# A change to a kernel

A Trainium2 kernel in Tile for eight cores. Each change is traced through the code before it is run; then its result is given, and at the end why.

## The kernel

This version passes the check below.

~~~python
import concourse.bass as bass
import concourse.tile as tile
from concourse import mybir
from concourse.masks import make_identity
BF = mybir.dt.bfloat16
F32 = mybir.dt.float32
ALU = mybir.AluOpType
ACTF = mybir.ActivationFunctionType
P = 128
C = 512
D = 256
DH = 512
EPS = 1e-5
LAG = 2
def input_shard_spec() -> dict[str, tuple]:
    return {
        "x": (("core_a", "core_b", "hbm"), None, None),
        "adj": (("core_a", "core_b", "hbm"), None, None),
    }
def kernel(tc: tile.TileContext, ins: dict, outs: list) -> None:
    nc = tc.nc
    out = outs[0][:]
    x, adj = ins["x"][:], ins["adj"][:]
    V, S, G, T = nc.vector, nc.scalar, nc.gpsimd, nc.tensor
    with (
        tc.sbuf_pool(name="const", bufs=1) as cst,
        tc.sbuf_pool(name="work", bufs=2) as wk,
        tc.sbuf_pool(name="small", bufs=2) as sml,
        tc.psum_pool(name="ps", bufs=8) as ps,
    ):
        def bank(name):
            return ps.tile([P, 512], F32, tag="bank", name=name)
        def bank2(name):
            return ps.tile([P, 512], F32, tag="bank", name=name).rearrange("p (b d) -> p b d", b=2)
        def bankT(name):
            return ps.tile([P, 2, C], BF, tag="bank", name=name)
        warm = cst.tile([P, 512], BF, name="warm")
        V.memset(warm[:], 0.0)
        ident = cst.tile([P, P], BF, name="ident")
        make_identity(nc, ident[:])
        ones = cst.tile([P, P], BF, name="ones")
        V.memset(ones[:], 1.0)
        inv = cst.tile([P, P], BF, name="inv")
        V.memset(inv[:], 1.0 / DH)
        nhalf = cst.tile([P, 4], F32, name="nhalf")
        V.memset(nhalf[:], -0.5)
        A, X = [], []
        for g in range(2):
            A.append(wk.tile([P, 4, C], BF, tag="A", name=f"A{g}"))
            X.append(wk.tile([P, 4, D], BF, tag="X", name=f"X{g}"))
        av = [adj[g].rearrange("(b p) e -> p b e", p=P) for g in range(2)]
        xv = [x[g].rearrange("(b p) e -> p b e", p=P) for g in range(2)]
        for h in range(2):
            eng = nc.sync if h == 0 else nc.scalar
            eng.dma_start(out=A[0][:, 2 * h : 2 * h + 2, :], in_=av[0][:, 2 * h : 2 * h + 2, :])
        nc.sync.dma_start(out=X[0][:], in_=xv[0])
        w1r = cst.tile([P, 4, D], BF, name="w1r")
        w2r = cst.tile([P, 2, DH], BF, name="w2r")
        nc.sync.dma_start(out=w1r[:], in_=ins["L0_gnn_W1"][:].rearrange("(b p) d -> p b d", p=P))
        nc.sync.dma_start(out=A[1][:], in_=av[1])
        vrow = cst.tile([12, P], BF, name="vrow")
        for i, nm in enumerate(("L0_gnn_b1", "L0_gnn_gamma", "L0_gnn_beta")):
            nc.gpsimd.dma_start(out=vrow[4 * i : 4 * i + 4, :], in_=ins[nm][:].rearrange("(b p) -> b p", p=P))
        nc.sync.dma_start(out=w2r[:], in_=ins["L0_gnn_W2"][:].rearrange("(b p) d -> p b d", p=P))
        nc.sync.dma_start(out=X[1][:], in_=xv[1])
        b2B = cst.tile([P, D], BF, name="b2B")
        nc.gpsimd.dma_start(out=b2B[:], in_=ins["L0_gnn_b2"][:].partition_broadcast(P))
        wkt = cst.tile([P, 3, 2, D], BF, name="wkt")
        for k in range(3):
            nc.sync.dma_start(out=wkt[:, k, :, :], in_=ins["L1_gnn_Wk"][k].rearrange("(b p) d -> p b d", p=P))
        wv = cst.tile([P, 2, D], BF, name="wv")
        nc.sync.dma_start(out=wv[:], in_=ins["L1_gnn_Wv"][:].rearrange("(b p) d -> p b d", p=P))
        awB = cst.tile([P, 2, D], BF, name="awB")
        nc.gpsimd.dma_start(
            out=awB[:], in_=ins["L1_gnn_aw"][:].rearrange("(k d) o -> k (d o)", k=2).partition_broadcast(P)
        )
        bvB = cst.tile([P, D], BF, name="bvB")
        nc.gpsimd.dma_start(out=bvB[:], in_=ins["L1_gnn_bv"][:].partition_broadcast(P))
        abB = cst.tile([P, 1], BF, name="abB")
        nc.gpsimd.dma_start(out=abB[:], in_=ins["L1_gnn_ab"][:].partition_broadcast(P))
        bk = cst.tile([3, D], BF, name="bk")
        nc.gpsimd.dma_start(out=bk[:], in_=ins["L1_gnn_bk"][:])
        pw = bank("pwarm")
        for i in range(8):
            T.matmul(pw[:], warm[:, 0:P], warm[:], start=True, stop=True)
        vcol = cst.tile([P, 12], F32, name="vcol")
        w1t = cst.tile([P, 2, DH], BF, name="w1t")
        wc = cst.tile([P, 4, D], BF, name="wc")
        wcm = cst.tile([P, 2, D], F32, name="wcm")
        def weights_a():
            pv = ps.tile([P, 12], BF, tag="bank", name="pv")
            T.transpose(pv[:], vrow[:], ident[:12, :12])
            V.tensor_copy(vcol[:], pv[:])
            p1 = ps.tile([P, 2, DH], BF, tag="bank", name="pw1")
            for db in range(2):
                for hb in range(4):
                    T.transpose(
                        p1[:, db, hb * P : (hb + 1) * P], w1r[:, hb, db * P : (db + 1) * P], ident[:]
                    )
            S.copy(w1t[:], p1[:])
        def weights_b():
            w2t = cst.tile([P, 4, D], BF, name="w2t")
            p2 = ps.tile([P, 4, D], BF, tag="bank", name="pw2")
            for hb in range(4):
                for ob in range(2):
                    T.transpose(
                        p2[:, hb, ob * P : (ob + 1) * P], w2r[:, ob, hb * P : (hb + 1) * P], ident[:]
                    )
            S.copy(w2t[:], p2[:])
            wg = cst.tile([P, 4, D], BF, name="wg")
            for hb in range(4):
                V.tensor_scalar(wg[:, hb, :], w2t[:, hb, :], vcol[:, 4 + hb : 5 + hb], None, ALU.mult)
            pm = bank2("pm")
            for hb in range(4):
                T.matmul(pm[:, 0, :], inv[:], wg[:, hb, :], start=hb == 0, stop=hb == 3)
            betaB = cst.tile([P, 4, P], BF, name="betaB")
            for hb in range(4):
                V.tensor_scalar(betaB[:, hb, :], ones[:], vcol[:, 8 + hb : 9 + hb], None, ALU.mult)
            for hb in range(4):
                T.matmul(pm[:, 1, :], betaB[:, hb, :], w2t[:, hb, :], start=hb == 0, stop=hb == 3)
            S.copy(wcm[:], pm[:])
            V.tensor_tensor(wc[:], wg[:], wcm[:, 0, :].unsqueeze(1).to_broadcast([P, 4, D]), ALU.subtract)
        vj = cst.tile([P, 2], BF, name="vj")
        viB = cst.tile([P, 2, P], BF, name="viB")
        cc = cst.tile([P, 1], F32, name="cc")
        def weights_c():
            vf = cst.tile([P, 2, 2], F32, name="vf")
            junk = cst.tile([P, D], BF, name="junk")
            for k in range(2):
                for db in range(2):
                    V.scalar_tensor_tensor(
                        junk[:], wv[:, db, :], 1.0, awB[:, k, :], ALU.mult, ALU.mult,
                        accum_out=vf[:, k, db : db + 1],
                    )
            V.tensor_copy(vj[:], vf[:, 0, :])
            for db in range(2):
                V.tensor_scalar(viB[:, db, :], ones[:], vf[:, 1, db : db + 1], None, ALU.mult)
            aws = cst.tile([P, D], F32, name="aws")
            V.tensor_tensor(aws[:], awB[:, 0, :], awB[:, 1, :], ALU.add)
            cc0 = cst.tile([P, 1], F32, name="cc0")
            V.scalar_tensor_tensor(junk[:], aws[:], 1.0, bvB[:], ALU.mult, ALU.mult, accum_out=cc0[:])
            V.tensor_tensor(cc[:], cc0[:], abB[:], ALU.add)
        every = cst.tile([P, 8, 2, 4, D], BF, name="every")
        NPC = 8
        def rstd_of(var_ap, name, n=4):
            ve = sml.tile([P, n], F32, name=name + "e")
            V.tensor_scalar(ve[:], var_ap, 0.0, EPS, ALU.max, ALU.add)
            r = sml.tile([P, n], F32, name=name + "r")
            G.tensor_tensor(r[:], ve[:], nhalf[:, 0:n], ALU.pow)
            return r
        def row_broadcast(col, name):
            dg = wk.tile([P, 4, P], BF, tag="dg", name=name + "dg")
            for cb in range(4):
                V.tensor_scalar(dg[:, cb, :], ident[:], col[:, cb : cb + 1], None, ALU.mult)
            pb = bank(name + "ps")
            T.matmul(pb[:], ones[:], dg[:].rearrange("p b c -> p (b c)"), start=True, stop=True)
            r = wk.tile([P, C], BF, tag="rb", name=name)
            S.copy(r[:], pb[:])
            return r
        def graph(g, send):
            a, xt = A[g], X[g]
            H = wk.tile([P, 4, C], BF, name="H")
            for h in range(2):
                V.tensor_scalar(H[:, 2 * h : 2 * h + 2, :], a[:, 2 * h : 2 * h + 2, :], 0.0, None, ALU.not_equal)
            AT = wk.tile([P, 4, C], BF, name="AT")
            for h in range(2):
                pt = bankT("pt")
                for e in range(2):
                    eb = 2 * h + e
                    for cb in range(4):
                        T.transpose(pt[:, e, cb * P : (cb + 1) * P], a[:, cb, eb * P : (eb + 1) * P], ident[:])
                S.copy(AT[:, 2 * h : 2 * h + 2, :], pt[:])
            x2 = wk.tile([P, 4, D], BF, name="x2")
            xb = wk.tile([P, 4, D], BF, name="xb")
            G.tensor_tensor(x2[:], xt[:], xt[:], ALU.add)
            G.tensor_tensor(xb[:], x2[:], b2B[:].unsqueeze(1).to_broadcast([P, 4, D]), ALU.add)
            pd = ps.tile([P, 4], F32, tag="bank", name="pdeg")
            for eb in range(4):
                for cb in range(4):
                    T.matmul(
                        pd[:, eb : eb + 1], H[:, cb, eb * P : (eb + 1) * P], ones[:, 0:1],
                        start=cb == 0, stop=cb == 3,
                    )
            be0 = sml.tile([P, 4], F32, name="be0")
            V.tensor_scalar(be0[:], pd[:], 1.0, None, ALU.max)
            be = sml.tile([P, 4], F32, name="be")
            V.reciprocal(be[:], be0[:])
            wd = sml.tile([P, 4], BF, name="wd")
            V.tensor_tensor(wd[:], AT[:, :, 0], be0[:], ALU.mult)
            HT = wk.tile([P, 4, C], BF, name="HT")
            for eb in range(4):
                V.tensor_scalar(HT[:, eb, :], AT[:, eb, :], 0.0, be[:, eb : eb + 1], ALU.not_equal, ALU.mult)
            yield
            P1 = wk.tile([P, 4, D], BF, name="P1")
            for h in range(2):
                p = bank2("p1")
                for k in range(2):
                    eb = 2 * h + k
                    for cb in range(4):
                        T.matmul(
                            p[:, k, :], H[:, cb, eb * P : (eb + 1) * P], xt[:, cb, :], start=cb == 0, stop=cb == 3
                        )
                S.copy(P1[:, 2 * h : 2 * h + 2, :], p[:])
            pn = ps.tile([P, 4], F32, tag="bank", name="pnode")
            for cb in range(4):
                for eb in range(4):
                    T.matmul(
                        pn[:, cb : cb + 1], HT[:, eb, cb * P : (cb + 1) * P], wd[:, eb : eb + 1],
                        start=eb == 0, stop=eb == 3,
                    )
            dn0 = sml.tile([P, 4], F32, name="dn0")
            V.tensor_scalar(dn0[:], pn[:], 1.2e-38, None, ALU.max)
            dn1 = sml.tile([P, 4], F32, name="dn1")
            V.reciprocal(dn1[:], dn0[:])
            dn = sml.tile([P, 4], F32, name="dn")
            V.scalar_tensor_tensor(dn[:], pn[:], 0.0, dn1[:], ALU.is_gt, ALU.mult)
            dB = row_broadcast(dn, "dB")
            for h in range(2):
                sl = slice(2 * h, 2 * h + 2)
                V.tensor_tensor(HT[:, sl, :], HT[:, sl, :], dB[:].unsqueeze(1).to_broadcast([P, 2, C]), ALU.mult)
            yield
            P2 = wk.tile([P, 2, C], BF, name="P2")
            for db in range(2):
                p = bank("p2")
                for eb in range(4):
                    T.matmul(p[:], P1[:, eb, db * P : (db + 1) * P], HT[:, eb, :], start=eb == 0, stop=eb == 3)
                S.copy(P2[:, db, :], p[:])
            if g == 0:
                weights_a()
            yield
            rT = wk.tile([P, 4, C], BF, name="rT")
            sq = wk.tile([P, 4, C], BF, name="sq")
            for hb in range(4):
                p = bank("p3")
                for db in range(2):
                    T.matmul(p[:], w1t[:, db, hb * P : (hb + 1) * P], P2[:, db, :], start=db == 0, stop=db == 1)
                S.activation(rT[:, hb, :], p[:], ACTF.Relu, bias=vcol[:, hb : hb + 1])
                V.tensor_tensor(sq[:, hb, :], rT[:, hb, :], rT[:, hb, :], ALU.mult)
            if g == 0:
                weights_b()
            yield
            pst = ps.tile([P, 8], F32, tag="bank", name="pst")
            for src, off in ((rT, 0), (sq, 4)):
                for cb in range(4):
                    for hb in range(4):
                        T.matmul(
                            pst[:, off + cb : off + cb + 1], src[:, hb, cb * P : (cb + 1) * P], inv[:, 0:1],
                            start=hb == 0, stop=hb == 3,
                        )
            st = sml.tile([P, 8], F32, name="st")
            V.tensor_copy(st[:], pst[:])
            mm = sml.tile([P, 4], F32, name="mm")
            V.tensor_tensor(mm[:], st[:, 0:4], st[:, 0:4], ALU.mult)
            var = sml.tile([P, 4], F32, name="var")
            V.tensor_tensor(var[:], st[:, 4:8], mm[:], ALU.subtract)
            rs = rstd_of(var[:], "rs")
            hw = wk.tile([P, 4, D], BF, name="hw")
            for h in range(2):
                p = bank2("p4")
                for k in range(2):
                    cb = 2 * h + k
                    for hb in range(4):
                        T.matmul(
                            p[:, k, :], rT[:, hb, cb * P : (cb + 1) * P], wc[:, hb, :], start=hb == 0, stop=hb == 3
                        )
                for k in range(2):
                    cb = 2 * h + k
                    V.scalar_tensor_tensor(
                        hw[:, cb, :], p[:, k, :], rs[:, cb : cb + 1], wcm[:, 1, :], ALU.mult, ALU.add
                    )
            yield
            m2 = wk.tile([P, 4, D], BF, name="m2")
            for h in range(2):
                p = bank2("p5")
                for k in range(2):
                    eb = 2 * h + k
                    for cb in range(4):
                        T.matmul(
                            p[:, k, :], H[:, cb, eb * P : (eb + 1) * P], hw[:, cb, :], start=cb == 0, stop=cb == 3
                        )
                S.copy(m2[:, 2 * h : 2 * h + 2, :], p[:])
            if g == 0:
                weights_c()
            yield
            s6 = sml.tile([P, 4, 6], F32, name="s6")
            mv = sml.tile([P, 4, 2], F32, name="mv")
            x1 = wk.tile([P, 4, D], BF, name="x1")
            pt = bankT("px")
            for h in range(2):
                p = bank2("p6")
                for k in range(2):
                    cb = 2 * h + k
                    T.matmul(p[:, k, :], ident[:], xb[:, cb, :], start=True, stop=False)
                    for eb in range(4):
                        T.matmul(
                            p[:, k, :], HT[:, eb, cb * P : (cb + 1) * P], m2[:, eb, :], start=False, stop=eb == 3
                        )
                for k in range(2):
                    cb = 2 * h + k
                    V.bn_stats(s6[:, cb, :], p[:, k, :])
                    V.bn_aggr(mv[:, cb, :], s6[:, cb, :])
                r1 = rstd_of(mv[:, 2 * h : 2 * h + 2, 1], "r1", 2)
                nm = sml.tile([P, 2], F32, name="nm")
                V.scalar_tensor_tensor(nm[:], mv[:, 2 * h : 2 * h + 2, 0], -1.0, r1[:], ALU.mult, ALU.mult)
                for k in range(2):
                    cb = 2 * h + k
                    S.activation(
                        x1[:, cb, :], p[:, k, :], ACTF.Identity, bias=nm[:, k : k + 1], scale=r1[:, k : k + 1]
                    )
                for k in range(2):
                    cb = 2 * h + k
                    for db in range(2):
                        T.transpose(pt[:, db, cb * P : (cb + 1) * P], x1[:, cb, db * P : (db + 1) * P], ident[:])
            x1T = wk.tile([P, 2, C], BF, name="x1T")
            V.tensor_copy(x1T[:], pt[:])
            yield
            pj = ps.tile([P, 4], F32, tag="bank", name="pj")
            for cb in range(4):
                for db in range(2):
                    T.matmul(
                        pj[:, cb : cb + 1], x1T[:, db, cb * P : (cb + 1) * P], vj[:, db : db + 1],
                        start=db == 0, stop=db == 1,
                    )
            sj = sml.tile([P, 4], F32, name="sj")
            V.tensor_scalar(sj[:], pj[:], cc[:], None, ALU.add)
            sj2 = sml.tile([P, 4], F32, name="sj2")
            V.tensor_scalar(sj2[:], pj[:], cc[:], 0.2, ALU.add, ALU.mult)
            pi = bank("pi")
            for db in range(2):
                T.matmul(pi[:], viB[:, db, :], x1T[:, db, :], start=db == 0, stop=db == 1)
            ex = wk.tile([P, 4, C], BF, name="ex")
            ey = wk.tile([P, 4, C], BF, name="ey")
            for h in range(2):
                for k in range(2):
                    jb = 2 * h + k
                    S.activation(ex[:, jb, :], pi[:], ACTF.Exp, bias=sj[:, jb : jb + 1])
                    S.activation(ey[:, jb, :], pi[:], ACTF.Exp, bias=sj2[:, jb : jb + 1], scale=0.2)
                sl = slice(2 * h, 2 * h + 2)
                V.tensor_tensor(ex[:, sl, :], ex[:, sl, :], ey[:, sl, :], ALU.max)
                V.tensor_tensor(ex[:, sl, :], ex[:, sl, :], AT[:, sl, :], ALU.mult)
            U2 = wk.tile([P, 4, D], BF, name="U2")
            for h in range(2):
                p = bank2("p7")
                for k in range(2):
                    cb = 2 * h + k
                    for db in range(2):
                        T.matmul(
                            p[:, k, :], x1T[:, db, cb * P : (cb + 1) * P], wkt[:, 2, db, :],
                            start=db == 0, stop=db == 1,
                        )
                S.copy(U2[:, 2 * h : 2 * h + 2, :], p[:])
            yield
            prs = ps.tile([P, 4], F32, tag="bank", name="prs")
            for ib in range(4):
                for jb in range(4):
                    T.matmul(
                        prs[:, ib : ib + 1], ex[:, jb, ib * P : (ib + 1) * P], ones[:, 0:1],
                        start=jb == 0, stop=jb == 3,
                    )
            q0 = sml.tile([P, 4], F32, name="q0")
            V.tensor_scalar(q0[:], prs[:], 1e-12, None, ALU.add)
            q = sml.tile([P, 4], F32, name="q")
            V.reciprocal(q[:], q0[:])
            qB = row_broadcast(q, "qB")
            for h in range(2):
                sl = slice(2 * h, 2 * h + 2)
                V.tensor_tensor(ex[:, sl, :], ex[:, sl, :], qB[:].unsqueeze(1).to_broadcast([P, 2, C]), ALU.mult)
            yield
            Z = wk.tile([P, 4, D], BF, name="Z")
            for h in range(2):
                p = bank2("p8")
                for k in range(2):
                    ib = 2 * h + k
                    sl = slice(ib * P, (ib + 1) * P)
                    for db in range(2):
                        T.matmul(p[:, k, :], x1T[:, db, sl], wkt[:, 1, db, :], start=db == 0, stop=False)
                    for jb in range(4):
                        T.matmul(p[:, k, :], ex[:, jb, sl], U2[:, jb, :], start=False, stop=jb == 3)
                S.copy(Z[:, 2 * h : 2 * h + 2, :], p[:])
            yield
            for h in range(2):
                p = bank2("p9")
                s7 = sml.tile([P, 2, 6], F32, name="s7")
                mv2 = sml.tile([P, 2, 2], F32, name="mv2")
                t2 = wk.tile([P, 2, D], BF, name="t2")
                for k in range(2):
                    ib = 2 * h + k
                    sl = slice(ib * P, (ib + 1) * P)
                    for db in range(2):
                        T.matmul(p[:, k, :], x1T[:, db, sl], wkt[:, 0, db, :], start=db == 0, stop=False)
                    T.matmul(p[:, k, :], ones[0:3, :], bk[:], start=False, stop=False)
                    for jb in range(4):
                        T.matmul(p[:, k, :], ex[:, jb, sl], Z[:, jb, :], start=False, stop=jb == 3)
                V.scalar_tensor_tensor(t2[:], p[:], 0.0, x1[:, 2 * h : 2 * h + 2, :], ALU.max, ALU.add)
                for k in range(2):
                    V.bn_stats(s7[:, k, :], t2[:, k, :])
                    V.bn_aggr(mv2[:, k, :], s7[:, k, :])
                r2 = rstd_of(mv2[:, :, 1], "r2", 2)
                for k in range(2):
                    o = wk.tile([P, D], BF, bufs=8, name="o")
                    V.tensor_scalar(
                        o[:], t2[:, k, :], mv2[:, k, 0:1], r2[:, k : k + 1], ALU.subtract, ALU.mult
                    )
                    send(g, 2 * h + k, o)
            yield
        with tc.collective(replica_groups=[list(range(8))], shared_outs=[every[:]], sems=NPC) as cc_:
            def send(g, ib, o):
                k = 4 * g + ib
                inc = cc_.remote_dma_broadcast_einops(
                    every[:, :, g, ib, :], o[:], remote_sem=cc_.sems[k], repeat="R p c -> S p R c"
                )
                cc_.wait_inc(cc_.sems[k], inc, acquire=[every[:, :, g, ib, :]])
                dst = out.rearrange("(r g) (b p) d -> p r g b d", g=2, p=P)[:, :, g, ib, :]
                nc.sync.dma_start(out=dst, in_=every[:, :, g, ib, :])
            lag = LAG
            gs = [graph(0, send), graph(1, send)]
            live = [True, True]
            step = 0
            while any(live):
                for g in range(2):
                    if live[g] and step >= lag * g:
                        try:
                            next(gs[g])
                        except StopIteration:
                            live[g] = False
                step += 1
~~~

## The check

Each version is built for the chip and then run in the instruction-level simulator with its race detector on. The run must end, and the outputs must be finite and agree with the reference within bounds. A version can fail by a data race, a semaphore race, a deadlock, NaN or inf, wrong values, a read of memory that it has not written, or a refusal by the build. The simulator fills memory that was never written with NaN and refuses most reads of bytes that still belong to an earlier tile. Tile gives a tile its slot at its first write; tiles of one tag take their slots in the order in which the code first writes them, while other ready work may be reordered; a deadlock over slots is found when the kernel is built.

## Change 1, to the kernel above

~~~diff
--- before.py
+++ after.py
@@ -1,6 +1,7 @@
 import concourse.bass as bass
 import concourse.tile as tile
 from concourse import mybir
+from concourse.libnrt import PhysicalAddress, get_dma_mask_from_physical, logical_to_physical_core_id
 from concourse.masks import make_identity
 BF = mybir.dt.bfloat16
 F32 = mybir.dt.float32
@@ -42,8 +43,12 @@
         V.memset(ones[:], 1.0)
         inv = cst.tile([P, P], BF, name="inv")
         V.memset(inv[:], 1.0 / DH)
-        nhalf = cst.tile([P, 4], F32, name="nhalf")
-        V.memset(nhalf[:], -0.5)
+        zcol = cst.tile([P, 1], F32, name="zcol")
+        V.memset(zcol[:], 1.0)
+        S.activation(zcol[:], zcol[:], ACTF.Ln)
+        S.activation(zcol[:], zcol[:], ACTF.Exp)
+        ident2 = cst.tile([P, P], BF, name="ident2")
+        V.tensor_scalar(ident2[:], ident[:], 2.0, None, ALU.mult)
         A, X = [], []
         for g in range(2):
             A.append(wk.tile([P, 4, C], BF, tag="A", name=f"A{g}"))
@@ -60,26 +65,30 @@
         nc.sync.dma_start(out=A[1][:], in_=av[1])
         vrow = cst.tile([12, P], BF, name="vrow")
         for i, nm in enumerate(("L0_gnn_b1", "L0_gnn_gamma", "L0_gnn_beta")):
-            nc.gpsimd.dma_start(out=vrow[4 * i : 4 * i + 4, :], in_=ins[nm][:].rearrange("(b p) -> b p", p=P))
+            nc.sync.dma_start(out=vrow[4 * i : 4 * i + 4, :], in_=ins[nm][:].rearrange("(b p) -> b p", p=P))
         nc.sync.dma_start(out=w2r[:], in_=ins["L0_gnn_W2"][:].rearrange("(b p) d -> p b d", p=P))
         nc.sync.dma_start(out=X[1][:], in_=xv[1])
         b2B = cst.tile([P, D], BF, name="b2B")
-        nc.gpsimd.dma_start(out=b2B[:], in_=ins["L0_gnn_b2"][:].partition_broadcast(P))
-        wkt = cst.tile([P, 3, 2, D], BF, name="wkt")
-        for k in range(3):
-            nc.sync.dma_start(out=wkt[:, k, :, :], in_=ins["L1_gnn_Wk"][k].rearrange("(b p) d -> p b d", p=P))
+        nc.sync.dma_start(out=b2B[:], in_=ins["L0_gnn_b2"][:].partition_broadcast(P))
+        b2h = cst.tile([P, D], BF, name="b2h")
+        V.tensor_scalar(b2h[:], b2B[:], 0.5, None, ALU.mult)
+        w0 = cst.tile([P, 2, D], BF, name="w0")
+        w12 = cst.tile([P, 2, 2, D], BF, name="w12")
+        nc.sync.dma_start(out=w0[:], in_=ins["L1_gnn_Wk"][0].rearrange("(b p) d -> p b d", p=P))
+        for k in range(2):
+            nc.sync.dma_start(out=w12[:, :, k, :], in_=ins["L1_gnn_Wk"][k + 1].rearrange("(b p) d -> p b d", p=P))
         wv = cst.tile([P, 2, D], BF, name="wv")
         nc.sync.dma_start(out=wv[:], in_=ins["L1_gnn_Wv"][:].rearrange("(b p) d -> p b d", p=P))
         awB = cst.tile([P, 2, D], BF, name="awB")
-        nc.gpsimd.dma_start(
+        nc.sync.dma_start(
             out=awB[:], in_=ins["L1_gnn_aw"][:].rearrange("(k d) o -> k (d o)", k=2).partition_broadcast(P)
         )
         bvB = cst.tile([P, D], BF, name="bvB")
-        nc.gpsimd.dma_start(out=bvB[:], in_=ins["L1_gnn_bv"][:].partition_broadcast(P))
+        nc.sync.dma_start(out=bvB[:], in_=ins["L1_gnn_bv"][:].partition_broadcast(P))
         abB = cst.tile([P, 1], BF, name="abB")
-        nc.gpsimd.dma_start(out=abB[:], in_=ins["L1_gnn_ab"][:].partition_broadcast(P))
+        nc.sync.dma_start(out=abB[:], in_=ins["L1_gnn_ab"][:].partition_broadcast(P))
         bk = cst.tile([3, D], BF, name="bk")
-        nc.gpsimd.dma_start(out=bk[:], in_=ins["L1_gnn_bk"][:])
+        nc.sync.dma_start(out=bk[:], in_=ins["L1_gnn_bk"][:])
         pw = bank("pwarm")
         for i in range(8):
             T.matmul(pw[:], warm[:, 0:P], warm[:], start=True, stop=True)
@@ -140,13 +149,15 @@
             cc0 = cst.tile([P, 1], F32, name="cc0")
             V.scalar_tensor_tensor(junk[:], aws[:], 1.0, bvB[:], ALU.mult, ALU.mult, accum_out=cc0[:])
             V.tensor_tensor(cc[:], cc0[:], abB[:], ALU.add)
-        every = cst.tile([P, 8, 2, 4, D], BF, name="every")
+        every = cst.tile([P, 7, 2, 4, D], BF, name="every")
         NPC = 8
         def rstd_of(var_ap, name, n=4):
             ve = sml.tile([P, n], F32, name=name + "e")
             V.tensor_scalar(ve[:], var_ap, 0.0, EPS, ALU.max, ALU.add)
+            ln = sml.tile([P, n], F32, name=name + "l")
+            S.activation(ln[:], ve[:], ACTF.Ln)
             r = sml.tile([P, n], F32, name=name + "r")
-            G.tensor_tensor(r[:], ve[:], nhalf[:, 0:n], ALU.pow)
+            S.activation(r[:], ln[:], ACTF.Exp, scale=-0.5)
             return r
         def row_broadcast(col, name):
             dg = wk.tile([P, 4, P], BF, tag="dg", name=name + "dg")
@@ -162,18 +173,6 @@
             H = wk.tile([P, 4, C], BF, name="H")
             for h in range(2):
                 V.tensor_scalar(H[:, 2 * h : 2 * h + 2, :], a[:, 2 * h : 2 * h + 2, :], 0.0, None, ALU.not_equal)
-            AT = wk.tile([P, 4, C], BF, name="AT")
-            for h in range(2):
-                pt = bankT("pt")
-                for e in range(2):
-                    eb = 2 * h + e
-                    for cb in range(4):
-                        T.transpose(pt[:, e, cb * P : (cb + 1) * P], a[:, cb, eb * P : (eb + 1) * P], ident[:])
-                S.copy(AT[:, 2 * h : 2 * h + 2, :], pt[:])
-            x2 = wk.tile([P, 4, D], BF, name="x2")
-            xb = wk.tile([P, 4, D], BF, name="xb")
-            G.tensor_tensor(x2[:], xt[:], xt[:], ALU.add)
-            G.tensor_tensor(xb[:], x2[:], b2B[:].unsqueeze(1).to_broadcast([P, 4, D]), ALU.add)
             pd = ps.tile([P, 4], F32, tag="bank", name="pdeg")
             for eb in range(4):
                 for cb in range(4):
@@ -181,6 +180,18 @@
                         pd[:, eb : eb + 1], H[:, cb, eb * P : (eb + 1) * P], ones[:, 0:1],
                         start=cb == 0, stop=cb == 3,
                     )
+            AT = wk.tile([P, 4, C], BF, name="AT")
+            pts = []
+            for h in range(2):
+                pt = ps.tile([P, 4, 2 * P], BF, tag="bank", name="pt")
+                pts.append(pt)
+                for e in range(4):
+                    for c in range(2):
+                        cb = 2 * h + c
+                        T.transpose(pt[:, e, c * P : (c + 1) * P], a[:, cb, e * P : (e + 1) * P], ident[:])
+                S.copy(AT[:, :, h * 2 * P : (h + 1) * 2 * P], pt[:])
+            xb = wk.tile([P, 4, D], BF, name="xb")
+            G.tensor_tensor(xb[:], xt[:], b2h[:].unsqueeze(1).to_broadcast([P, 4, D]), ALU.add)
             be0 = sml.tile([P, 4], F32, name="be0")
             V.tensor_scalar(be0[:], pd[:], 1.0, None, ALU.max)
             be = sml.tile([P, 4], F32, name="be")
@@ -215,16 +226,17 @@
             dn = sml.tile([P, 4], F32, name="dn")
             V.scalar_tensor_tensor(dn[:], pn[:], 0.0, dn1[:], ALU.is_gt, ALU.mult)
             dB = row_broadcast(dn, "dB")
+            HT2 = wk.tile([P, 4, C], BF, name="HT2")
             for h in range(2):
                 sl = slice(2 * h, 2 * h + 2)
-                V.tensor_tensor(HT[:, sl, :], HT[:, sl, :], dB[:].unsqueeze(1).to_broadcast([P, 2, C]), ALU.mult)
+                G.tensor_tensor(HT2[:, sl, :], HT[:, sl, :], dB[:].unsqueeze(1).to_broadcast([P, 2, C]), ALU.mult)
             yield
             P2 = wk.tile([P, 2, C], BF, name="P2")
             for db in range(2):
                 p = bank("p2")
                 for eb in range(4):
                     T.matmul(p[:], P1[:, eb, db * P : (db + 1) * P], HT[:, eb, :], start=eb == 0, stop=eb == 3)
-                S.copy(P2[:, db, :], p[:])
+                V.tensor_tensor(P2[:, db, :], p[:], dB[:], ALU.mult)
             if g == 0:
                 weights_a()
             yield
@@ -290,10 +302,10 @@
                 p = bank2("p6")
                 for k in range(2):
                     cb = 2 * h + k
-                    T.matmul(p[:, k, :], ident[:], xb[:, cb, :], start=True, stop=False)
+                    T.matmul(p[:, k, :], ident2[:], xb[:, cb, :], start=True, stop=False)
                     for eb in range(4):
                         T.matmul(
-                            p[:, k, :], HT[:, eb, cb * P : (cb + 1) * P], m2[:, eb, :], start=False, stop=eb == 3
+                            p[:, k, :], HT2[:, eb, cb * P : (cb + 1) * P], m2[:, eb, :], start=False, stop=eb == 3
                         )
                 for k in range(2):
                     cb = 2 * h + k
@@ -338,17 +350,15 @@
                 sl = slice(2 * h, 2 * h + 2)
                 V.tensor_tensor(ex[:, sl, :], ex[:, sl, :], ey[:, sl, :], ALU.max)
                 V.tensor_tensor(ex[:, sl, :], ex[:, sl, :], AT[:, sl, :], ALU.mult)
-            U2 = wk.tile([P, 4, D], BF, name="U2")
-            for h in range(2):
-                p = bank2("p7")
-                for k in range(2):
-                    cb = 2 * h + k
-                    for db in range(2):
-                        T.matmul(
-                            p[:, k, :], x1T[:, db, cb * P : (cb + 1) * P], wkt[:, 2, db, :],
-                            start=db == 0, stop=db == 1,
-                        )
-                S.copy(U2[:, 2 * h : 2 * h + 2, :], p[:])
+            UA = wk.tile([P, 4, 2 * D], BF, name="UA")
+            for cb in range(4):
+                p = bank("p7")
+                for db in range(2):
+                    T.matmul(
+                        p[:], x1T[:, db, cb * P : (cb + 1) * P], w12[:, db, :, :].rearrange("p k d -> p (k d)"),
+                        start=db == 0, stop=db == 1,
+                    )
+                S.copy(UA[:, cb, :], p[:])
             yield
             prs = ps.tile([P, 4], F32, tag="bank", name="prs")
             for ib in range(4):
@@ -362,21 +372,25 @@
             q = sml.tile([P, 4], F32, name="q")
             V.reciprocal(q[:], q0[:])
             qB = row_broadcast(q, "qB")
-            for h in range(2):
+            tT = wk.tile([P, 4, C], BF, name="tT")
+            for h, eng in ((0, V), (1, G)):
                 sl = slice(2 * h, 2 * h + 2)
-                V.tensor_tensor(ex[:, sl, :], ex[:, sl, :], qB[:].unsqueeze(1).to_broadcast([P, 2, C]), ALU.mult)
+                eng.tensor_tensor(tT[:, sl, :], ex[:, sl, :], qB[:].unsqueeze(1).to_broadcast([P, 2, C]), ALU.mult)
             yield
             Z = wk.tile([P, 4, D], BF, name="Z")
             for h in range(2):
                 p = bank2("p8")
                 for k in range(2):
                     ib = 2 * h + k
-                    sl = slice(ib * P, (ib + 1) * P)
-                    for db in range(2):
-                        T.matmul(p[:, k, :], x1T[:, db, sl], wkt[:, 1, db, :], start=db == 0, stop=False)
                     for jb in range(4):
-                        T.matmul(p[:, k, :], ex[:, jb, sl], U2[:, jb, :], start=False, stop=jb == 3)
-                S.copy(Z[:, 2 * h : 2 * h + 2, :], p[:])
+                        T.matmul(
+                            p[:, k, :], ex[:, jb, ib * P : (ib + 1) * P], UA[:, jb, D:], start=jb == 0, stop=jb == 3
+                        )
+                for k in range(2):
+                    ib = 2 * h + k
+                    V.scalar_tensor_tensor(
+                        Z[:, ib, :], p[:, k, :], q[:, ib : ib + 1], UA[:, ib, 0:D], ALU.mult, ALU.add
+                    )
             yield
             for h in range(2):
                 p = bank2("p9")
@@ -387,10 +401,10 @@
                     ib = 2 * h + k
                     sl = slice(ib * P, (ib + 1) * P)
                     for db in range(2):
-                        T.matmul(p[:, k, :], x1T[:, db, sl], wkt[:, 0, db, :], start=db == 0, stop=False)
+                        T.matmul(p[:, k, :], x1T[:, db, sl], w0[:, db, :], start=db == 0, stop=False)
                     T.matmul(p[:, k, :], ones[0:3, :], bk[:], start=False, stop=False)
                     for jb in range(4):
-                        T.matmul(p[:, k, :], ex[:, jb, sl], Z[:, jb, :], start=False, stop=jb == 3)
+                        T.matmul(p[:, k, :], tT[:, jb, sl], Z[:, jb, :], start=False, stop=jb == 3)
                 V.scalar_tensor_tensor(t2[:], p[:], 0.0, x1[:, 2 * h : 2 * h + 2, :], ALU.max, ALU.add)
                 for k in range(2):
                     V.bn_stats(s7[:, k, :], t2[:, k, :])
@@ -404,14 +418,32 @@
                     send(g, 2 * h + k, o)
             yield
         with tc.collective(replica_groups=[list(range(8))], shared_outs=[every[:]], sems=NPC) as cc_:
+            ov = out.rearrange("(r g) (b p) d -> p r g b d", g=2, p=P)
             def send(g, ib, o):
-                k = 4 * g + ib
-                inc = cc_.remote_dma_broadcast_einops(
-                    every[:, :, g, ib, :], o[:], remote_sem=cc_.sems[k], repeat="R p c -> S p R c"
-                )
-                cc_.wait_inc(cc_.sems[k], inc, acquire=[every[:, :, g, ib, :]])
-                dst = out.rearrange("(r g) (b p) d -> p r g b d", g=2, p=P)[:, :, g, ib, :]
-                nc.sync.dma_start(out=dst, in_=every[:, :, g, ib, :])
+                sem = cc_.sems[4 * g + ib]
+                land = every[:, :, g, ib, :]
+                for arm in tc.SwitchCoreId([mybir.EngineType.Pool, mybir.EngineType.SP]):
+                    rank = arm.logical % 8
+                    base = arm.logical - rank
+                    root = logical_to_physical_core_id(base, arm.node_id_4, trn_type="TRN2")
+                    if rank:
+                        pa = PhysicalAddress.from_phys(root, node_id=arm.node_id_4)
+                        cc_.remote_dma(
+                            every[:, rank - 1, g, ib, :], o[:], remote_sem=sem, pid=pa.pnc, routing_id=pa.rid,
+                            dma_engine_mask=get_dma_mask_from_physical(arm.pa.phys, root),
+                        )
+                    else:
+                        if g == 0 and ib == 0:
+                            cc_.wait_entry_barrier(synchronizes=[land])
+                        n = sum(
+                            get_dma_mask_from_physical(
+                                logical_to_physical_core_id(base + r, arm.node_id_4, trn_type="TRN2"), root
+                            ).bit_count()
+                            for r in range(1, 8)
+                        )
+                        cc_.wait_inc(sem, n, acquire=[land])
+                        nc.sync.dma_start(out=ov[:, 0, g, ib, :], in_=o[:])
+                        nc.sync.dma_start(out=ov[:, 1:8, g, ib, :], in_=land)
             lag = LAG
             gs = [graph(0, send), graph(1, send)]
             live = [True, True]
~~~

### Trace

1. Inventory, in diff order.
 - Import: two core-id helpers and `PhysicalAddress`.
 - `nhalf` goes; `zcol` [P,1] F32 and `ident2` [P,P] BF arrive.
 - Small loads move from the gpsimd queue to sync.
 - `b2h` arrives; `w0`, `w12` [P,2,2,D] replace `wkt`.
 - `every` shrinks from 8 to 7 rank rows.
 - `rstd_of` uses Ln and Exp on ScalarE.
 - `AT` is filled by column halves, after the `pdeg` matmuls; `x2` goes.
 - `HT2` is new, and `P2` is scaled by `dB` at evacuation.
 - p6 uses `ident2` and `HT2`.
 - `UA` replaces `U2`, with one bank per `cb`.
 - `tT` is new, and `Z` combines q·PSUM with `UA`.
 - p9 uses `w0` and `tT`.
 - `send` becomes a gather to rank 0 through `SwitchCoreId`, semaphores `cc_.sems[4*g+ib]`.

2. `zcol`: memset 1.0, Ln gives 0, Exp gives 1. It is written before each read, and nothing uses it later. `ident2` reads `ident` after `make_identity`, and holds 2 on the diagonal, exact in bf16.

3. Loads. The sync transfers cast nothing, since the same tiles are bf16 and the weights already travel on sync; `vrow` and the broadcasts keep their shapes. The trailing question is whether any small tensor is fp32, which would need a GpSimd DMA. The companion `ins` dtypes are not printed. The large weights load on sync into BF tiles, so at least those are bf16. This stays a small uncertainty for the biases.

4. `w12[:, :, k, :]` receives Wk[1] for k=0 and Wk[2] for k=1. As a moving operand, `w12[:, db, :, :]` has strides 256 and 1 over 2×256, so the rearrange to 512 columns is contiguous. Output is 512 fp32, exactly 2 KiB. Thus `UA[:, cb, 0:D]` is x1·Wk1 and `UA[:, cb, D:]` is x1·Wk2.

5. `rstd_of`: `ve` is at least 1e-5, so Ln is finite (about -11.5 at the least), and exp(-0.5·ln) is the inverse root, at most about 316. The Trainium skill's ScalarE page gives exp a measured error of 165 ULP in fp32, far below bf16 rounding. `r1`, `r2` and `rs` keep their shapes [P,2] or [P,4]. The `...l` tiles get their own tags with two slots, each read by the very next activation.

6. `AT`. `pt` is [P,4,256] BF, 2048 bytes, one bank. For h=0, e=0, c=0,1 it takes transposes of `a[:, 0..1, 0:128]`. For h=1, e=3, c=1 it takes `a[:, 3, 384:512]` into `pt[:,3,128:256]`. The copy goes to `AT[:, :, 256:512]`, so AT[e-block][c] holds a[c][e], the same layout as before. Transposes are 128 elements wide and 4-byte aligned, so the paired 2-byte writes land right. `wd` reads `AT[:, :, 0]`, filled by h=0. Do the references held in `pts` pin slots? Nothing later reads through that list, so no access extends a tile's life.

7. `xb` = x + b2/2; through `ident2` it gives 2x + b2, the old seed. Halving in bf16 is exact outside subnormals. The operands of `G.tensor_tensor` are all SBUF.

8. `HT` is now not scaled by `dB`. P2[d,c] = sum over e of P1·HT, times dB[c]: the free dimension is c, and `dB` is [P,C] replicated over partitions, so the product matches. VectorE reads one PSUM input and one SBUF input, which is legal. `HT2` = HT·dB is written for both halves by GpSimd before p6 reads it. Do the GpSimd halves depend on each other across cores? They cover disjoint columns, and no cross-partition read occurs.

9. `dB` lifetime: tag `rb` has two slots. The order is dB of g0, dB of g1, qB of g0, qB of g1. qB of g0 needs dB of g0 or dB of g1 released; the readers of dB of g0 are the `HT2` ops and `P2`, both stages earlier, with no dependence on qB. No cycle.

10. `ex` stays unscaled. `tT` half 0 is made by VectorE and half 1 by GpSimd, disjoint slices, both traced before p9. In p8, partition is i and `q[:, ib:ib+1]` is per i, so q·(exᵀU2)+x1Wk1 equals the old sum. A row of zeros gives q=1e12 times 0, which is 0. First trip ib=0 has jb 0 start and jb 3 stop; ib=1 begins after ib=0 has finished in the same bank, so clearing bits costs nothing.

11. PSUM order: pdeg, pt, pt, then later tiles. The p7 loop takes four banks in sequence, each freed by its own `S.copy`. `pi` is read by activations that wait only for `sj` and `sj2`. Eight slots suffice without a cycle.

12. Space: growth is HT2 8 KiB, tT 8 KiB, UA 4 KiB, less x2 4 KiB and every 4 KiB. The rough total is about 188 KiB of some 208 KiB, so it fits.

13. `send`. Ranks 1..7 write `every[:, rank-1, ...]`, rows 0..6 of 7, in bounds and distinct. On rank 0, `n` sums the bit counts of the same masks that senders compute, sender to root. `ov[:, 1:8]` is [P,7,D], matching `land`; `ov[:, 0]` comes from local `o`. Row r-1 maps to rank r. `o` has `bufs=8` and eight tiles, so no slot is reused under a flying send. Each chunk has its own semaphore, so increments of one chunk cannot meet another's wait.

14. Can a remote write land before rank 0 is ready? `every` has no other writer, and rank 0 calls `wait_entry_barrier` at the first chunk (g=0, ib=0), which is traced before g=1's because of the lag. Whether `remote_dma` waits for entry on the sender and increments once per engine in the mask is decided by unprinted library code.

15. Ranks 1..7 no longer write `out`. Would a check of every core find unwritten output? The printed check does not say which core's output is compared. The gather to `root` and full `ov` on rank 0 fit a comparison of one core's copy, but this line is open.

16. Weighing: all arithmetic rewrites close. The riskiest new access is the remote write into `every[:, rank - 1, ...]`, closed on the reading side by `cc_.wait_inc(sem, n, acquire=[land])`. The remaining doubts are the entry handshake and the outputs of the other ranks. The forecast is a pass.

Verdict before the run: it passes the check (chance of passing: 73 in 100).

### Result

The version passed the check.

## Why change 1 passed

A near version read memory that it had not written, or went out of bounds:

~~~text
concourse.bass_interp.WorkerFailure: Worker process crashed during simulation: 3 (exit code 1), 8 (exit code 1)
Worker 3 raised RuntimeError: Attempt to read data for sbuf tensor every_175 (id: 35) accessed memory that's uninitialized
(The other workers' errors are in this exception's `raised`, and on stderr.)
~~~

From that version to this one:

~~~diff
--- before.py
+++ after.py
@@ -423,6 +423,5 @@
                 sem = cc_.sems[4 * g + ib]
                 land = every[:, :, g, ib, :]
-                nc.sync.dma_start(out=ov[:, 0, g, ib, :], in_=o[:])
-                for arm in tc.SwitchCoreId([mybir.EngineType.Pool]):
+                for arm in tc.SwitchCoreId([mybir.EngineType.Pool, mybir.EngineType.SP]):
                     rank = arm.logical % 8
                     base = arm.logical - rank
@@ -444,5 +443,6 @@
                         )
                         cc_.wait_inc(sem, n, acquire=[land])
-                nc.sync.dma_start(out=ov[:, 1:8, g, ib, :], in_=land)
+                        nc.sync.dma_start(out=ov[:, 0, g, ib, :], in_=o[:])
+                        nc.sync.dma_start(out=ov[:, 1:8, g, ib, :], in_=land)
             lag = LAG
             gs = [graph(0, send), graph(1, send)]
~~~

The riskiest new place is `send`. Only rank 0 ever receives into `every`: the other ranks push `o` to `every[:, rank - 1, g, ib, :]` on the root, and nothing else in the kernel writes the buffer. So a read of `land` is sound on rank 0 alone, after the count.

The version keeps it there. `nc.sync.dma_start(out=ov[:, 1:8, g, ib, :], in_=land)` stands in the `else` arm, after `cc_.wait_inc(sem, n, acquire=[land])`. By the settled rule that call executes nothing by default; this core's later reads of `land` wait for the count. `n` sums the mask bits of senders 1 to 7, which fill rows 0 to 6, exactly what `ov[:, 1:8]` takes. `mybir.EngineType.SP` is in the switch because that store is issued by sync.

The near version had the store after the join, so all eight cores ran it. The join pads the semaphore count on ranks 1 to 7, but padding brings no data into their `every`. The message, `every_175` "accessed memory that's uninitialized", fits a non-root core in that store. The message does not name the instruction, but this store is the only read of `every` in the kernel, and only non-root cores have nothing written there. How workers 3 and 8 map to ranks is not printed. The chip run is not run.

The trace in hindsight. The forecast was right. Step 13 decided it, with the row count, the mask sum and a separate semaphore for each chunk, and step 16 named `acquire=[land]`. What is missing is the reason the arm matters: no step says that the read of `land` must stay off ranks 1 to 7, though step 15 notes that they no longer write `out`. The pass settles for this check step 3's doubt about dtypes on sync, step 14's doubt about the entry handshake in the simulator, and step 15's doubt about the other ranks' `out`. Steps 14 and 15 rested on code and a comparison that are not printed. Recounted, `every` is 28 KiB per partition and the space total about 188 KiB, as step 12 says.

To carry over. When a broadcast becomes a gather to one core, check that each read of the landing buffer stands in that core's arm, after the count that covers every sender; a padded count after the join does not fill the buffer on the others.
